# A change to a kernel

A Trainium2 kernel in Tile for eight cores. Each change is traced through the code before it is run; then its result is given, and at the end why.

## The inputs

From the reference program:

~~~python
kernel_name = 'mk_xattn_ffn_d1_seqx_r4_8b2873'
~~~

The reference program's inputs, by name, type and shape, before any split over the cores:

~~~text
x: bfloat16 [32, 128, 256]
ctx_768: bfloat16 [32, 128, 192]
L0_xattn_Wq: bfloat16 [256, 256]
L0_xattn_bq: bfloat16 [256]
L0_xattn_Wk: bfloat16 [192, 256]
L0_xattn_bk: bfloat16 [256]
L0_xattn_Wv: bfloat16 [192, 256]
L0_xattn_bv: bfloat16 [256]
L0_xattn_Wo: bfloat16 [256, 256]
L0_xattn_bo: bfloat16 [256]
L0_ffn_clip_x: bfloat16 [1]
L0_ffn_clip_down: bfloat16 [1]
L0_ffn_w_gate: bfloat16 [704, 256]
L0_ffn_w_up: bfloat16 [704, 256]
L0_ffn_w_down: bfloat16 [256, 704]
~~~

## The kernel

This version passes the check below.

~~~python
import numpy as np
from concourse.libnrt import get_dma_mask_from_physical, logical_to_physical_core_id
import concourse.tile as tile
from concourse import bass, mybir
F32 = mybir.dt.float32
BF16 = mybir.dt.bfloat16
I8 = mybir.dt.int8
AF = mybir.ActivationFunctionType
OP = mybir.AluOpType
AX = mybir.AxisListType
ET = mybir.EngineType
GROUPS = [list(range(8))]
B, T, C, CK, H, D, I = 4, 128, 256, 192, 16, 16, 704
NT = B * T
IR = I // 8
HR = C // 8
ITILES = [(t, 128) for t in range(5)] + [(5, 64)]
MAGIC = 12582912.0
EPS = 1e-5
def input_shard_spec():
    ax = ("core_a", "core_b", "hbm")
    return {
        "x": (ax, None, None),
        "ctx_768": (ax, None, None),
        "L0_ffn_w_gate": (ax, None),
        "L0_ffn_w_up": (ax, None),
        "L0_ffn_w_down": (ax, None),
    }
def kernel(tc, ins, outs):
    nc = tc.nc
    out = outs[0]
    from contextlib import ExitStack
    V, A, P, PE = nc.vector, nc.scalar, nc.gpsimd, nc.tensor
    with ExitStack() as es:
        cst = es.enter_context(tc.sbuf_pool(name="cst", bufs=1))
        sb = es.enter_context(tc.sbuf_pool(name="sb", bufs=1))
        wk = es.enter_context(tc.sbuf_pool(name="wk", bufs=3))
        es.enter_context(tc.manual_schedule(engines={ET.PE, ET.Activation, ET.DVE, ET.Pool, ET.SP}))
        xt = [cst.tile([128, 2, C], BF16, name=f"xt{h}") for h in range(2)]
        ct = [cst.tile([128, 2, CK], BF16, name=f"ct{h}") for h in range(2)]
        wq = cst.tile([128, 2, C], BF16, name="wq")
        bq = cst.tile([1, C], BF16, name="bq")
        wk_ = cst.tile([97, 2, C], BF16, name="wk_")
        wv_ = cst.tile([97, 2, C], BF16, name="wv_")
        wo = cst.tile([128, 2, C], BF16, name="wo")
        bo = cst.tile([128, C], BF16, name="bo")
        clips = cst.tile([1, 2], BF16, name="clips")
        wgu = cst.tile([IR, 2, C], BF16, name="wgu")
        wd = cst.tile([HR, I], BF16, name="wd")
        V.memset(bo[:], 0.0)
        A.dma_start(out=ct[0][:], in_=ins["ctx_768"][0:2].rearrange("b q c -> q b c"))
        nc.sync.dma_start(out=xt[0][:], in_=ins["x"][0:2].rearrange("b q c -> q b c"))
        nc.sync.dma_start(out=xt[1][:], in_=ins["x"][2:4].rearrange("b q c -> q b c"))
        A.dma_start(out=wk_[0:96, :, :], in_=ins["L0_xattn_Wk"].rearrange("(t p) n -> p t n", p=96))
        nc.sync.dma_start(out=wk_[96:97, 1, :], in_=ins["L0_xattn_bk"][None, :])
        nc.sync.dma_start(out=wq[:], in_=ins["L0_xattn_Wq"].rearrange("(t p) n -> p t n", p=128))
        nc.sync.dma_start(out=bq[:], in_=ins["L0_xattn_bq"][None, :])
        nc.sync.dma_start(out=wv_[0:96, :, :], in_=ins["L0_xattn_Wv"].rearrange("(t p) n -> p t n", p=96))
        nc.sync.dma_start(out=wv_[96:97, 1, :], in_=ins["L0_xattn_bv"][None, :])
        nc.sync.dma_start(out=ct[1][:], in_=ins["ctx_768"][2:4].rearrange("b q c -> q b c"))
        nc.sync.dma_start(out=wo[:], in_=ins["L0_xattn_Wo"].rearrange("(t p) n -> p t n", p=128))
        nc.sync.dma_start(out=bo[0:1, :], in_=ins["L0_xattn_bo"][None, :])
        A.preload_act_table_set("natural_log_exp_and_others")
        ident = cst.tile([128, 128], BF16, name="ident")
        identf = cst.tile([128, 128], F32, name="identf")
        mask = cst.tile([128, 2], F32, name="mask")
        warm = cst.tile([128, 512], BF16, name="warm")
        eps_t = cst.tile([128, 1], F32, name="eps_t")
        ones_b = cst.tile([1, 256], BF16, name="ones_b")
        ones_k = cst.tile([128, 128], BF16, name="ones_k")
        cT = sb.tile([97, 2, NT], BF16, name="cT")
        Va = sb.tile([128, B, H, D + 1], BF16, name="Va")
        P.memset(ident[:], 0.0)
        P.affine_select(ident[:], ident[:], [[-1, 128]], OP.not_equal, 1.0, 0, 1)
        V.memset(warm[:], 0.0)
        V.memset(cT[96:97, :, :], 1.0)
        V.memset(eps_t[:], EPS)
        V.memset(ones_b[:], 1.0)
        P.memset(ones_k[:], 1.0)
        V.tensor_reduce(
            mask[:], ident[:].rearrange("p (g a e) -> p a g e", g=4, a=2), AX.XY, OP.add
        )
        P.memset(Va[:, :, :, D : D + 1], 1.0)
        P.dma_start(out=wgu[:, 0, :], in_=ins["L0_ffn_w_gate"][:, :])
        P.dma_start(out=wgu[:, 1, :], in_=ins["L0_ffn_w_up"][:, :])
        P.dma_start(out=wd[:], in_=ins["L0_ffn_w_down"][:, :])
        P.dma_start(out=clips[:, 0:1], in_=ins["L0_ffn_clip_x"][None, :])
        P.dma_start(out=clips[:, 1:2], in_=ins["L0_ffn_clip_down"][None, :])
        P.tensor_copy(identf[:], ident[:])
        xn = sb.tile([128, B, C], BF16, name="xn")
        xnT = sb.tile([128, 2, NT], BF16, name="xnT")
        QT = sb.tile([128, 2, NT], BF16, name="QT")
        Km = sb.tile([128, 2, 2, NT], BF16, name="Km")
        st1 = sb.tile([128, B, 6], F32, name="st1")
        mv1 = sb.tile([128, B, 2], F32, name="mv1")
        rs1 = sb.tile([128, B], F32, name="rs1")
        qb = sb.tile([128, 2], F32, name="qb")
        kraw = sb.tile([128, 2, 2 * T], BF16, name="kraw")
        def rstd_of(rs, mv):
            A.activation(rs, mv, AF.Ln, bias=eps_t[:])
            A.activation(rs, rs, AF.Exp, scale=-0.5)
        x1 = sb.tile([128, B, C], F32, name="x1")
        xn2 = sb.tile([128, B, C], F32, name="xn2")
        amx = sb.tile([128, B + 1], F32, name="amx")
        wdq = sb.tile([HR, I], BF16, name="wdq")
        msg = sb.tile([128, 4, IR], BF16, name="msg")
        msgd = sb.tile([128, 6, HR], BF16, name="msgd")
        ev = sb.tile([128, 4, 8, IR], BF16, name="ev")
        evd = sb.tile([128, 8, 6, HR], BF16, name="evd")
        P.memset(msgd[:], 0.0)
        krow = cst.tile([1, 2, 128], F32, name="krow")
        xq = sb.tile([128, 2, NT], BF16, name="xq")
        xq8 = sb.tile([128, 2, NT], I8, name="xq8")
        xTs = sb.tile([128, 2, 2 * T], F32, name="xTs")
        hT = sb.tile([128, 6, NT], BF16, name="hT")
        amh = sb.tile([128, 2, 6], F32, name="amh")
        V.memset(amh[:], 0.0)
        V.memset(hT[64:128, 5, :], 0.0)
        psA = es.enter_context(tc.psum_pool(name="psA", bufs=1))
        if True:
            def ps(shape, dt, name, tag, bufs):
                return psA.tile(shape, dt, name=name, tag=tag, bufs=bufs)
            misc = lambda shape, dt, name: ps(shape, dt, name, "misc", 1)
            def warm_up(n, w, cols=512):
                for _ in range(n):
                    PE.matmul(w[:, 0:cols], lhsT=warm[:, 0:128], rhs=warm[:, 0:cols], start=True, stop=True)
            def ctx_T(h):
                p = misc([96, 2, 2 * T], BF16, "cps")
                for bb in range(2):
                    for kt in range(2):
                        PE.transpose(p[:, kt, bb * T : (bb + 1) * T], ct[h][:, bb, kt * 96 : (kt + 1) * 96], ident[:])
                A.copy(cT[0:96, :, h * 256 : (h + 1) * 256], p[:])
            def k_mm(h, p, t):
                hs = slice(h * 256, (h + 1) * 256)
                cs = slice(t * 128, (t + 1) * 128)
                PE.matmul(p, lhsT=wk_[0:96, 0, cs], rhs=cT[0:96, 0, hs], start=True, stop=False)
                PE.matmul(p, lhsT=wk_[:, 1, cs], rhs=cT[:, 1, hs], start=False, stop=True)
            def k_evac(h, p, t, par, act):
                o = Km[:, t, par, h * 256 : (h + 1) * 256]
                if act:
                    A.activation(o, p, AF.Copy, scale=mask[:, par : par + 1])
                else:
                    V.tensor_scalar(o, p, mask[:, par : par + 1], None, OP.mult)
            def v_mm(h):
                p = misc([128, 2, C], F32, "vps")
                for bb in range(2):
                    ts = slice((2 * h + bb) * T, (2 * h + bb + 1) * T)
                    PE.matmul(p[:, bb, :], lhsT=cT[0:96, 0, ts], rhs=wv_[0:96, 0, :], start=True, stop=False)
                    PE.matmul(p[:, bb, :], lhsT=cT[:, 1, ts], rhs=wv_[:, 1, :], start=False, stop=True)
                A.copy(Va[:, 2 * h : 2 * h + 2, :, 0:D], p[:].rearrange("p b (h d) -> p b h d", d=D))
            def ln1_stats(h, bb):
                V.bn_stats(st1[:, 2 * h + bb, :], xt[h][:, bb, :])
                V.bn_aggr(mv1[:, 2 * h + bb, :], st1[:, 2 * h + bb, :])
            def ln1_rstd(h):
                rstd_of(rs1[:, 2 * h : 2 * h + 2], mv1[:, 2 * h : 2 * h + 2, 1])
            def x_T(h, p, kt):
                for bb in range(2):
                    PE.transpose(p[:, bb * T : (bb + 1) * T], xn[:, 2 * h + bb, kt * 128 : (kt + 1) * 128], ident[:])
            def q_bias():
                p = ps([128, 2], F32, "qbp", "ST", 3)
                for t in range(2):
                    PE.matmul(p[:, t : t + 1], lhsT=bq[:, t * 128 : (t + 1) * 128], rhs=ones_b[:, 0:1], start=True, stop=True)
                V.tensor_scalar(qb[:], p[:], 0.25, None, OP.mult)
            def q_mm(h, p, t):
                hs = slice(h * 256, (h + 1) * 256)
                cs = slice(t * 128, (t + 1) * 128)
                for kt in range(2):
                    PE.matmul(p, lhsT=wq[:, kt, cs], rhs=xnT[:, kt, hs], start=kt == 0, stop=kt == 1)
            U = {}
            def rows(u):
                b, r = divmod(u, 4)
                return slice(b * T, (b + 1) * T), slice(32 * r, 32 * r + 32)
            def scores(us, ut):
                mms = [[], []]
                for u in us:
                    U[u] = {"S": ps([128, 4, T], F32, "S", "S", 2)}
                for u in ut:
                    U[u]["ST"] = ps([128, 4, T], F32, "ST", "ST", 3)
                for t in range(2):
                    for u in us:
                        ts, rs_ = rows(u)
                        mms[t].append((U[u]["S"][:, 2 * t : 2 * t + 2, :], QT[rs_, t, ts], Km[rs_, t, :, ts], dict(start=True, stop=True)))
                    for j in (2 * t, 2 * t + 1):
                        for u in ut:
                            ts, rs_ = rows(u)
                            mms[t].append((
                                U[u]["ST"][:, j, :], Km[rs_, j // 2, j % 2, ts], QT[rs_, j // 2, ts],
                                dict(start=j == 0, stop=False, skip_group_check=True),
                            ))
                for o, l, r_, kw in mms[0] + mms[1]:
                    PE.matmul(o, lhsT=l, rhs=r_, **kw)
            def S_max(u):
                m = wk.tile([128, 4], BF16, name="m", bufs=4)
                V.tensor_reduce(m[:], U[u]["S"][:], AX.X, OP.max, negate=True)
                U[u]["m"] = m
            def m_mm(u):
                ST, m = U[u]["ST"], U[u]["m"]
                for j in range(4):
                    PE.matmul(
                        ST[:, j, :], lhsT=m[:, j : j + 1].to_broadcast([128, 128]), rhs=ident[:],
                        start=False, stop=True, skip_group_check=True,
                    )
            def exp(u):
                PT = wk.tile([128, 4, T], BF16, name="PT", bufs=4)
                A.activation(PT[:], U[u]["ST"][:], AF.Exp)
                U[u]["PT"] = PT
            O, X = {}, {}
            def PV(u):
                b, r = divmod(u, 4)
                if r == 0:
                    O[b] = ps([128, H, D + 1], F32, "O", "O", 2)
                for j in range(4):
                    h = 8 * (j // 2) + 2 * r + (j % 2)
                    PE.matmul(O[b][:, h, :], lhsT=U[u]["PT"][:, j, :], rhs=Va[:, b, h, :], start=True, stop=True)
            def c1_rec(b):
                rec = wk.tile([128, H, 1], F32, name="rec")
                V.reciprocal(rec[:], O[b][:, :, D : D + 1])
                X.setdefault(b, {})["rec"] = rec
            def c1_mul(b):
                On = wk.tile([128, H, D], BF16, name="On")
                V.tensor_tensor(On[:], O[b][:, :, 0:D], X[b]["rec"][:].to_broadcast([128, H, D]), OP.mult)
                X[b]["On"] = On
            def c2(b):
                p = ps([128, 2, T], BF16, "oT_ps", *(("misc", 1) if b < 2 else ("O", 2)))
                oT = wk.tile([128, 2, T], BF16, name="oT")
                On = X[b]["On"][:].rearrange("p h d -> p (h d)")
                for t in range(2):
                    PE.transpose(p[:, t, :], On[:, t * 128 : (t + 1) * 128], ident[:])
                A.copy(oT[:], p[:])
                X[b]["oT"] = oT
            def c3a(b):
                xp = ps([128, C], F32, "xp", *(("misc", 1) if b < 2 else ("S", 2)))
                PE.matmul(xp[:], lhsT=ident[:], rhs=xt[b // 2][:, b % 2, :], start=True, stop=False)
                PE.matmul(xp[:], lhsT=ones_k[:], rhs=bo[:], start=False, stop=False)
                X.setdefault(b, {})["xp"] = xp
            def c3b(b):
                for t in range(2):
                    PE.matmul(X[b]["xp"][:], lhsT=X[b]["oT"][:, t, :], rhs=wo[:, t, :], start=False, stop=t == 1)
            def c4_stats(b):
                X[b]["st"] = wk.tile([128, 6], F32, name="st2")
                V.bn_stats(X[b]["st"][:], x1[:, b, :] if b == 0 else X[b]["xp"][:])
            def c4_aggr(b):
                X[b]["mv"] = wk.tile([128, 2], F32, name="mv2")
                V.bn_aggr(X[b]["mv"][:], X[b]["st"][:])
            def c4_copy(b):
                A.copy(x1[:, b, :], X[b]["xp"][:])
            def c4_rstd(b):
                rs2 = wk.tile([128, 1], F32, name="rs2")
                rstd_of(rs2[:], X[b]["mv"][:, 1:2])
                X[b]["rs"] = rs2
            def c4_nb(b):
                nb2 = wk.tile([128, 1], F32, name="nb2")
                V.tensor_scalar(nb2[:], X[b]["mv"][:, 0:1], -1.0, X[b]["rs"][:], OP.mult, OP.mult)
                X[b]["nb"] = nb2
            def c4_xn2(b):
                P.tensor_scalar(xn2[:, b, :], x1[:, b, :], X[b]["rs"][:], X[b]["nb"][:], OP.mult, OP.add)
            def c4_max(b):
                V.tensor_reduce(amx[:, b : b + 1], xn2[:, b, :], AX.X, OP.max, apply_absolute_value=True)
            W = {}
            am = wk.tile([IR, 3], F32, name="am_w", bufs=1)
            sc = wk.tile([IR, 3], F32, name="sc_w", bufs=1)
            inv = wk.tile([IR, 3], F32, name="inv_w", bufs=1)
            V.memset(am[:], 1.0)
            def w_absmax_gu():
                V.tensor_reduce(am[:, 0:2], wgu[:], AX.X, OP.max, apply_absolute_value=True)
            def w_absmax_d():
                V.tensor_reduce(am[0:HR, 2:3], wd[:], AX.X, OP.max, apply_absolute_value=True)
            def w_scale(c):
                V.tensor_scalar(sc[:, c], am[:, c], 1.0 / 127.0, None, OP.mult)
            def w_inv(c):
                V.reciprocal(inv[:, c], sc[:, c])
            GU, DN = slice(0, 2), slice(2, 3)
            gq = sb.tile([IR, 2, C], BF16, name="gq")
            def w_quant():
                for g in range(2):
                    tmp = wk.tile([IR, C], F32, name="tmp_gu", bufs=2)
                    P.tensor_scalar(tmp[:], wgu[:, g, :], inv[:, g : g + 1], MAGIC, OP.mult, OP.add)
                    P.tensor_scalar(gq[:, g, :], tmp[:], -MAGIC, sc[:, g : g + 1], OP.add, OP.mult)
            def w_quant_d():
                tmp = wk.tile([HR, I], F32, name="tmp_d", bufs=1)
                P.tensor_scalar(tmp[:], wd[:], inv[0:HR, 2:3], MAGIC, OP.mult, OP.add)
                P.tensor_scalar(wdq[:], tmp[:], -MAGIC, sc[0:HR, 2:3], OP.add, OP.mult)
            def w_T():
                p = misc([128, 4, IR], BF16, "wps")
                for g in range(2):
                    for kt in range(2):
                        PE.transpose(p[:, 2 * g + kt, :], gq[:, g, kt * 128 : (kt + 1) * 128], ident[0:IR, 0:IR])
                A.copy(msg[:], p[:])
            def w_Td():
                p = misc([128, 6, HR], BF16, "wpd")
                for t, n in ITILES:
                    PE.transpose(p[0:n, t, :], wdq[:, t * 128 : t * 128 + n], ident[0:HR, 0:HR])
                A.copy(msgd[:, 0:5, :], p[:, 0:5, :])
                A.copy(msgd[0:64, 5, :], p[0:64, 5, :])
            def w_send():
                with tc.collective(replica_groups=GROUPS, shared_outs=[ev[:], evd[:]], sems=2) as cc:
                    r0, r1 = cc.sems
                    inc = cc.remote_dma_broadcast_einops(ev[:], msg[:], remote_sem=r0, repeat="R p g f -> S p g R f")
                    incd = cc.remote_dma_broadcast_einops(evd[:], msgd[:], remote_sem=r1, repeat="R p t f -> S p R t f")
                    cc.wait_inc(r0, inc, acquire=[ev[:]])
                    cc.wait_inc(r1, incd, acquire=[evd[:]])
            def bn1(b):
                V.bn_stats(st1[:, b, :], xt[b // 2][:, b % 2, :])
            def ag1(b):
                V.bn_aggr(mv1[:, b, :], st1[:, b, :])
            def xn1(b):
                V.tensor_scalar(xn[:, b, :], xt[b // 2][:, b % 2, :], mv1[:, b, 0:1], rs1[:, b : b + 1], OP.subtract, OP.mult)
            wps = ps([128, 512], F32, "warmp", "ST", 3)
            warm_up(6, wps)
            cp = [ps([96, 2 * T], BF16, "cps", "O", 2) for _ in range(2)]
            for kt in range(2):
                for bb in range(2):
                    PE.transpose(cp[kt][:, bb * T : (bb + 1) * T], ct[0][:, bb, kt * 96 : (kt + 1) * 96], ident[:])
            warm_up(1, wps)
            ln1_stats(0, 0)
            ln1_stats(0, 1)
            ln1_rstd(0)
            bn1(2)
            A.copy(cT[0:96, 0, 0:256], cp[0][:])
            V.tensor_copy(cT[0:96, 1, 0:256], cp[1][:])
            xn1(0)
            xn1(1)
            bn1(3)
            kp = [ps([128, 2 * T], F32, "kps", "S", 2) for _ in range(2)]
            k_mm(0, kp[0][:], 0)
            xp_ = [ps([128, 2 * T], BF16, "xps", "O", 2) for _ in range(2)]
            x_T(0, xp_[0], 0)
            x_T(0, xp_[1], 1)
            k_mm(0, kp[1][:], 1)
            k_evac(0, kp[0][:], 0, 0, True)
            V.tensor_copy(xnT[:, 0, 0:256], xp_[0][:])
            q_bias()
            A.copy(xnT[:, 1, 0:256], xp_[1][:])
            k_evac(0, kp[0][:], 0, 1, True)
            k_evac(0, kp[1][:], 1, 0, False)
            ag1(2)
            ag1(3)
            k_evac(0, kp[1][:], 1, 1, False)
            qp = [ps([128, 2 * T], F32, "qps", "O", 2), ps([128, 2 * T], F32, "qps2", "O", 2)]
            for t in range(2):
                q_mm(0, qp[t][:], t)
            A.activation(QT[:, 0, 0:256], qp[0][:], AF.Identity, bias=qb[:, 0:1], scale=0.25)
            V.tensor_scalar(QT[:, 1, 0:256], qp[1][:], 0.25, qb[:, 1:2], OP.mult, OP.add)
            ln1_rstd(1)
            xn1(2)
            xn1(3)
            v_mm(0)
            kinv = cst.tile([1, 2], F32, name="kinv")
            def k0():
                A.activation(kinv[:], clips[:], AF.Exp, scale=-1.0)
            def k1():
                V.tensor_scalar(kinv[:], kinv[:], 127.0, 127.0, OP.mult, OP.add)
            def k2():
                V.reciprocal(kinv[:], kinv[:])
            def k3():
                V.tensor_copy(krow[:], kinv[:].unsqueeze(2).to_broadcast([1, 2, 128]))
            def run(tab, u):
                for f, *args in tab.get(u, []):
                    f(*args)
            def k_half1():
                p = ps([128, 2, 2 * T], F32, "kps1", "O", 2)
                for t in range(2):
                    k_mm(1, p[:, t, :], t)
                A.copy(kraw[:], p[:])
            def k_mask():
                for par in range(2):
                    P.tensor_scalar(Km[:, :, par, 256:512], kraw[:], mask[:, par : par + 1], None, OP.mult)
            def x_half1():
                p = ps([128, 2, 2 * T], BF16, "xps1", "O", 2)
                for kt in range(2):
                    x_T(1, p[:, kt, :], kt)
                A.copy(xnT[:, :, 256:512], p[:])
            def q_half1():
                p = misc([128, 2, 2 * T], F32, "qps1")
                for t in range(2):
                    q_mm(1, p[:, t, :], t)
                for t in range(2):
                    A.activation(QT[:, t, 256:512], p[:, t, :], AF.Identity, bias=qb[:, t : t + 1], scale=0.25)
            EARLY = {0: [(ctx_T, 1), (x_half1,)]}
            MID = {1: [(w_scale, DN), (w_inv, DN), (w_quant_d,), (k_mask,)], 2: [(w_scale, GU)]}
            LATE = {
                0: [(q_half1,), (k_half1,), (w_absmax_d,)],
                1: [(v_mm, 1), (w_absmax_gu,), (k0,)],
                2: [(w_inv, GU), (w_quant,), (k1,)],
                3: [(c1_rec, 0), (k2,), (c1_mul, 0), (w_Td,)],
                4: [(c2, 0), (w_T,), (w_send,), (k3,)],
                5: [(c1_rec, 1), (c1_mul, 1), (c3a, 0), (c3b, 0), (c4_copy, 0)],
                6: [(c2, 1)],
                7: [(c1_rec, 2), (c4_stats, 0), (c1_mul, 2), (c4_aggr, 0), (c3a, 1), (c3b, 1), (c4_rstd, 0), (c4_nb, 0), (c4_xn2, 0)],
            }
            scores((0, 1), (0, 1))
            for p in range(8):
                a_, b_ = 2 * p, 2 * p + 1
                S_max(a_)
                run(MID, p)
                S_max(b_)
                run(EARLY, p)
                scores((a_ + 2, b_ + 2) if p < 7 else (), (a_, b_) if p else ())
                m_mm(a_)
                exp(a_)
                m_mm(b_)
                exp(b_)
                if p:
                    PV(a_ - 2)
                    PV(a_ - 1)
                run(LATE, p)
            xT = [ps([128, 2, 2 * T], F32, "xT", "ST", 3) for _ in range(2)]
            def xn2_T(b):
                for t in range(2):
                    PE.transpose(xT[b // 2][:, t, (b % 2) * T : (b % 2 + 1) * T], xn2[:, b, t * 128 : (t + 1) * 128], identf[:])
            def c4_xn2_act(b):
                A.activation(xn2[:, b, :], X[b]["xp"][:], AF.Identity, bias=X[b]["nb"][:], scale=X[b]["rs"][:])
            wps = ps([128, 512], F32, "warmp", "ST", 3)
            PV(14)
            c3a(2)
            c2(2)
            c4_stats(1)
            c4_aggr(1)
            PV(15)
            c3a(3)
            c4_rstd(1)
            c4_copy(1)
            c3b(2)
            c1_rec(3)
            c4_nb(1)
            c1_mul(3)
            c4_xn2(1)
            c4_stats(2)
            c2(3)
            c4_aggr(2)
            xn2_T(0)
            warm_up(2, wps)
            c4_rstd(2)
            c4_max(0)
            c4_nb(2)
            c3b(3)
            warm_up(3, wps)
            c4_xn2_act(2)
            c4_copy(2)
            c4_stats(3)
            xn2_T(1)
            mm = wk.tile([128, 2], F32, name="mm", bufs=1)
            c4_aggr(3)
            c4_rstd(3)
            V.tensor_reduce(mm[:, 0:1], X[3]["xp"][:], AX.X, OP.max)
            V.tensor_reduce(mm[:, 1:2], X[3]["xp"][:], AX.X, OP.min)
            c4_max(1)
            V.tensor_scalar(amx[:, 3:5], mm[:], X[3]["mv"][:, 0:1], X[3]["rs"][:], OP.subtract, OP.mult)
            c4_max(2)
            xn2_T(2)
            warm_up(5, wps)
            c4_nb(3)
        def max_send(am, nm, behind):
            mine = cst.tile([1, 1], F32, name="mine" + nm)
            every = cst.tile([1, 8], F32, name="every" + nm)
            a1 = cst.tile([128, 1], F32, name="a1" + nm)
            V.tensor_reduce(a1[:], am, AX.X, OP.max, apply_absolute_value=True)
            behind()
            p1 = ps([1, 128], F32, "p1", "S", 2)
            PE.transpose(p1[:], a1[:], identf[:])
            V.tensor_reduce(mine[:], p1[:], AX.X, OP.max)
            with tc.collective(replica_groups=GROUPS, shared_outs=[every[:]], sems=1) as cc:
                (recv,) = cc.sems
                inc = cc.remote_dma_broadcast_einops(every[:], mine[:], remote_sem=recv, repeat="R p f -> S p (R f)")
                cc.wait_inc(recv, inc, acquire=[every[:]])
            return every
        def max_scale(every, k, nm):
            p2 = ps([128, 8], F32, "p2", "S", 2)
            PE.matmul(p2[:], lhsT=k, rhs=every[:], start=True, stop=True)
            s = cst.tile([128, 1], F32, name="s" + nm)
            inv = cst.tile([128, 1], F32, name="inv" + nm)
            V.tensor_reduce(s[:], p2[:], AX.X, OP.max)
            V.reciprocal(inv[:], s[:])
            return s, inv
        def behind_x():
            c4_xn2_act(3)
            A.copy(xTs[:], xT[0][:])
            c4_copy(3)
            A.preload_act_table(AF.Silu)
        everyx = max_send(amx[:], "x", behind_x)
        xn2_T(3)
        warm_up(1, wps)
        sx, invx = max_scale(everyx, krow[:, 0, :], "x")
        warm_up(4, wps)
        V.tensor_scalar(xq8[:, :, 0:256], xTs[:], invx[:], None, OP.mult)
        V.tensor_copy(xq[:, :, 0:256], xq8[:, :, 0:256])
        A.activation(xq8[:, :, 256:512], xT[1][:], AF.Copy, scale=invx[:])
        A.copy(xq[:, :, 256:512], xq8[:, :, 256:512])
        hmin = wk.tile([128, NT], BF16, name="hmin", bufs=1)
        if True:
            def h_min(t, n):
                V.tensor_scalar(hmin[0:n, :], hT[0:n, t, :], 1.0, None, OP.mult, OP.min, accum_out=amh[0:n, 1, t : t + 1])
            for t, n in ITILES:
                G = ps([128, NT], F32, "G", *(("S", 2) if t < 3 else ("ST", 3) if t < 5 else ("S", 2)))
                Up = ps([128, NT], F32, "Up", *(("O", 2) if t % 3 < 2 else ("misc", 1)))
                isl = slice(t * 128, t * 128 + n)
                for g, Pt in ((0, G), (1, Up)):
                    for hs in (slice(0, 256), slice(256, 512)) if t == 0 else (slice(0, 512),):
                        for kt in range(2):
                            PE.matmul(
                                Pt[0:n, hs], lhsT=ev[:, 2 * g + kt, :, :].rearrange("p r f -> p (r f)")[:, isl],
                                rhs=xq[:, kt, hs], start=kt == 0, stop=kt == 1,
                            )
                sg = wk.tile([128, NT], F32, name="sg")
                A.activation(sg[0:n, :], G[0:n, :], AF.Silu, scale=sx[0:n, :])
                V.tensor_tensor_reduce(
                    hT[0:n, t, :], Up[0:n, :], sg[0:n, :], sx[0:n, :], -3.0e38, OP.mult, OP.max, accum_out=amh[0:n, 0, t : t + 1]
                )
                if t:
                    h_min(t - 1, 128)
            h_min(5, 64)
        ot = sb.tile([128, B, C], BF16, name="ot")
        every = sb.tile([128, 8, B, C], BF16, name="every")
        hq8 = sb.tile([128, 6, NT], I8, name="hq8")
        hq = sb.tile([128, 6, NT], BF16, name="hq")
        if True:
            wps = ps([128, 512], F32, "warmp", "S", 2)
            warm_up(7, wps)
            everyh = max_send(amh[:].rearrange("p a t -> p (a t)"), "h", lambda: None)
            warm_up(3, wps)
            sh, invh = max_scale(everyh, krow[:, 1, :], "h")
            warm_up(6, wps)
            yps = []
            for b in range(B):
                ts = slice(b * T, (b + 1) * T)
                V.tensor_scalar(hq8[:, :, ts], hT[:, :, ts], invh[:], None, OP.mult)
                A.copy(hq[:, 0:4, ts], hq8[:, 0:4, ts])
                P.tensor_copy(hq[:, 4:6, ts], hq8[:, 4:6, ts])
                yp = ps([128, C], F32, "yp", *(("O", 2) if b < 2 else ("misc", 1) if b == 2 else ("ST", 3)))
                for t, n in ITILES:
                    PE.matmul(yp[:], lhsT=hq[0:n, t, ts], rhs=evd[0:n, :, t, :], start=t == 0, stop=t == 5)
                yps.append(yp)
            for b in range(B):
                V.scalar_tensor_tensor(ot[:, b, :], yps[b][:], sh[:], x1[:, b, :], OP.mult, OP.add)
            out_b = out.rearrange("(r b) q c -> b q r c", b=B)
            with tc.collective(replica_groups=GROUPS, shared_outs=[every[:]], sems=B) as cc:
                for arm in tc.SwitchCoreId([ET.Pool, ET.SP, ET.Activation], n=128):
                    r = arm.logical % 8
                    phys = [logical_to_physical_core_id(arm.logical - r + k, arm.node_id_4) for k in range(8)]
                    masks = [get_dma_mask_from_physical(p, phys[0]) for p in phys]
                    if r == 0:
                        cc.wait_entry_barrier(synchronizes=[])
                    for b in range(B):
                        if r:
                            cc.remote_dma(
                                every[:, r, b, :], ot[:, b, :], remote_sem=cc.sems[b],
                                pid=phys[0] % 8, routing_id=arm.pa.rid, dma_engine_mask=masks[r],
                            )
                        else:
                            inc = sum(bin(m).count("1") for m in masks[1:])
                            cc.wait_inc(cc.sems[b], inc, acquire=[every[:, :, b, :]])
                            A.dma_start(out=out[b], in_=ot[:, b, :])
                            nc.sync.dma_start(out=out_b[b][:, 1:8, :], in_=every[:, 1:8, b, :])
~~~

## The check

Each version is built for the chip and then run in the instruction-level simulator with its race detector on. The run must end, and the outputs must be finite and agree with the reference within bounds. A version can fail by a data race, a semaphore race, a deadlock, NaN or inf, wrong values, a read of memory that it has not written, or a refusal by the build. The simulator fills memory that was never written with NaN and refuses most reads of bytes that still belong to an earlier tile. Tile gives a tile its slot at its first write; tiles of one tag take their slots in the order in which the code first writes them, while other ready work may be reordered; a deadlock over slots is found when the kernel is built. The race detector takes semaphore waits and drains, with what follows from them, as order. Queue order serves between TensorE's matmuls and transposes, except in the row-tile case below; on another engine it does not order a compute instruction's write after an earlier compute instruction's read, whatever the distance. It also counts as data races, when nothing orders them, two engines on one PSUM bank and 32-partition quadrant, reads included; two matmuls from different row tiles of one tiling mode into one bank and quadrant; and two Pool instructions in which different Q7 cores both read or both write the same 16 partitions, the cores being counted from each operand's start partition. A wait on an engine's compute instruction covers its earlier compute instructions. Most reads of SBUF or PSUM bytes last written under another tensor's name are refused, padding included.

## Change 1, to the kernel above

~~~diff
--- before.py
+++ after.py
@@ -250,7 +250,7 @@
                 X[b]["rs"] = rs2
             def c4_nb(b):
                 nb2 = wk.tile([128, 1], F32, name="nb2")
-                V.tensor_scalar(nb2[:], X[b]["mv"][:, 0:1], -1.0, X[b]["rs"][:], OP.mult, OP.mult)
+                P.tensor_scalar(nb2[:], X[b]["mv"][:, 0:1], -1.0, X[b]["rs"][:], OP.mult, OP.mult)
                 X[b]["nb"] = nb2
             def c4_xn2(b):
                 P.tensor_scalar(xn2[:, b, :], x1[:, b, :], X[b]["rs"][:], X[b]["nb"][:], OP.mult, OP.add)
@@ -362,9 +362,10 @@
                 for t in range(2):
                     k_mm(1, p[:, t, :], t)
                 A.copy(kraw[:], p[:])
-            def k_mask():
+            def k_mask(b):
                 for par in range(2):
-                    P.tensor_scalar(Km[:, :, par, 256:512], kraw[:], mask[:, par : par + 1], None, OP.mult)
+                    ts, hs = slice(b * T, (b + 1) * T), slice((b - 2) * T, (b - 1) * T)
+                    P.tensor_scalar(Km[:, :, par, ts], kraw[:, :, hs], mask[:, par : par + 1], None, OP.mult)
             def x_half1():
                 p = ps([128, 2, 2 * T], BF16, "xps1", "O", 2)
                 for kt in range(2):
@@ -377,14 +378,14 @@
                 for t in range(2):
                     A.activation(QT[:, t, 256:512], p[:, t, :], AF.Identity, bias=qb[:, t : t + 1], scale=0.25)
             EARLY = {0: [(ctx_T, 1), (x_half1,)]}
-            MID = {1: [(w_scale, DN), (w_inv, DN), (w_quant_d,), (k_mask,)], 2: [(w_scale, GU)]}
+            MID = {1: [(w_scale, DN), (w_inv, DN), (w_quant_d,), (k_mask, 2)], 2: [(w_scale, GU)]}
             LATE = {
                 0: [(q_half1,), (k_half1,), (w_absmax_d,)],
-                1: [(v_mm, 1), (w_absmax_gu,), (k0,)],
-                2: [(w_inv, GU), (w_quant,), (k1,)],
-                3: [(c1_rec, 0), (k2,), (c1_mul, 0), (w_Td,)],
-                4: [(c2, 0), (w_T,), (w_send,), (k3,)],
-                5: [(c1_rec, 1), (c1_mul, 1), (c3a, 0), (c3b, 0), (c4_copy, 0)],
+                1: [(v_mm, 1), (w_absmax_gu,)],
+                2: [(w_inv, GU), (w_quant,), (k_mask, 3), (w_Td,), (k0,)],
+                3: [(c1_rec, 0), (k1,), (c1_mul, 0), (w_T,), (w_send,)],
+                4: [(c2, 0), (k2,)],
+                5: [(c1_rec, 1), (c1_mul, 1), (c3a, 0), (c3b, 0), (c4_copy, 0), (k3,)],
                 6: [(c2, 1)],
                 7: [(c1_rec, 2), (c4_stats, 0), (c1_mul, 2), (c4_aggr, 0), (c3a, 1), (c3b, 1), (c4_rstd, 0), (c4_nb, 0), (c4_xn2, 0)],
             }
@@ -414,42 +415,42 @@
             PV(14)
             c3a(2)
             c2(2)
+            PV(15)
+            c1_rec(3)
             c4_stats(1)
-            c4_aggr(1)
-            PV(15)
             c3a(3)
-            c4_rstd(1)
             c4_copy(1)
             c3b(2)
-            c1_rec(3)
+            c1_mul(3)
+            c4_aggr(1)
+            c2(3)
+            c4_rstd(1)
+            xn2_T(0)
+            c4_stats(2)
+            warm_up(1, wps)
+            c4_max(0)
+            c4_aggr(2)
+            c3b(3)
             c4_nb(1)
-            c1_mul(3)
             c4_xn2(1)
-            c4_stats(2)
-            c2(3)
-            c4_aggr(2)
-            xn2_T(0)
-            warm_up(2, wps)
             c4_rstd(2)
-            c4_max(0)
+            warm_up(3, wps)
             c4_nb(2)
-            c3b(3)
-            warm_up(3, wps)
+            c4_stats(3)
             c4_xn2_act(2)
-            c4_copy(2)
-            c4_stats(3)
             xn2_T(1)
             mm = wk.tile([128, 2], F32, name="mm", bufs=1)
             c4_aggr(3)
             c4_rstd(3)
+            c4_nb(3)
             V.tensor_reduce(mm[:, 0:1], X[3]["xp"][:], AX.X, OP.max)
+            c4_max(1)
             V.tensor_reduce(mm[:, 1:2], X[3]["xp"][:], AX.X, OP.min)
-            c4_max(1)
+            c4_max(2)
             V.tensor_scalar(amx[:, 3:5], mm[:], X[3]["mv"][:, 0:1], X[3]["rs"][:], OP.subtract, OP.mult)
-            c4_max(2)
             xn2_T(2)
+            c4_copy(2)
             warm_up(5, wps)
-            c4_nb(3)
         def max_send(am, nm, behind):
             mine = cst.tile([1, 1], F32, name="mine" + nm)
             every = cst.tile([1, 8], F32, name="every" + nm)
~~~

### Trace

1. The diff, hunk by hunk.
   - `c4_nb`: engine V becomes P. It touches `nb2` (tag "nb2", 3 slots), `mv2` and `rs2`.
   - `k_mask(b)`: one batch of `Km` and `kraw` per call, instead of columns 256:512 at once.
   - Tables: `(k_mask, 2)` stays in MID 1 and `(k_mask, 3)` goes to LATE 2. `w_Td` moves from LATE 3 to 2, and `w_T` and `w_send` from LATE 4 to 3. `k0`..`k3` each move one unit later. The "misc" tag (1 slot) sees a new order.
   - Tail: PV(15), `c1_rec(3)`, `c4_stats`, `c4_aggr`, `c4_max`, `c4_nb(3)` and `c4_copy(2)` are reordered, with one warm-up matmul fewer. Tags "S", "O", "ST", "misc" and the small wk tags are touched.

2. `P.tensor_scalar(nb2[:], X[b]["mv"][:, 0:1], -1.0, X[b]["rs"][:], OP.mult, OP.mult)`. Is it legal on GpSimd, which the Trainium skill says cannot touch PSUM? `mv2`, `rs2` and `nb2` are all wk tiles in SBUF, F32, [128,1] views. The form immediate-then-pointer already appears on P in `w_quant` (`-MAGIC, sc[:, g : g + 1]`). Legal.

3. New Pool neighbours: `c4_nb(0)` then `c4_xn2(0)` reads `nb2` as a pointer scalar. Can another Q7 core have written those partitions? Both instructions start at partition 0 and cover 128, so core k writes and reads 16k..16k+15 in both. The read after write is on a Tile tile, and Tile generates the semaphore for it. For b = 2 and 3 the reader is ScalarE in `c4_xn2_act`, a cross-engine edge that Tile also tracks. The value is -mean*rstd, unchanged.

4. Slots of `nb2`: writes in order b = 0, 1, 2, 3. The fourth takes the slot of b = 0, whose only reader is `c4_xn2(0)` in LATE 7, earlier in Pool order. `rs2` and `mv2` likewise: b = 3 needs b = 0's readers `c4_nb(0)` and `c4_xn2(0)`, both already issued when `c4_aggr(3)` and `c4_rstd(3)` come. No cycle.

5. `k_mask`: for b = 2, `ts` = 256:384 and `hs` = 0:128; for b = 3, `ts` = 384:512 and `hs` = 128:256. Out `Km[:, :, par, ts]` is [128,2,128] and in `kraw[:, :, hs]` is [128,2,128]. Two batches times two `par` values cover every element of the old write. `kraw` is written by `k_half1` in LATE 0, before MID 1.

6. Does `k_mask(3)` come too late? Scores at step p build S for units 2p+2 and 2p+3. Unit 8 (b = 2) is first scored at p = 3, after MID 1. Unit 12 (b = 3) is first scored at p = 5, after LATE 2. ST for unit 12 comes at p = 6. Every read follows its writer in code order, so Tile gives it a wait and nothing reads NaN. Units 8..11 read only 256:384, so splitting leaves no unwritten bytes in their path.

7. Pool order: `w_quant_d`, `k_mask(2)`, `w_quant`, `k_mask(3)`, then the send. `w_quant` needs `inv` columns 0:2 from `w_inv` GU, first in LATE 2; that V instruction needs `w_scale` GU in MID 2, and `w_absmax_gu` in LATE 1. All precede. `tmp_gu` has two slots, both consumed on Pool in order.

8. Tag "misc", one slot. New first-write order in the loop: `cps` for half 1 (EARLY 0), `qps1`, `vps`, `wpd` (LATE 2), `wps` (LATE 3), `oT_ps` 0 (LATE 4), `xp` 0 (LATE 5), `oT_ps` 1, `xp` 1 (LATE 7). Does any need a release that comes later in code? `wpd` is emptied by two `A.copy` lines in `w_Td`, `wps` by `A.copy(msg[:], p[:])`, and `oT_ps` by `A.copy(oT[:], p[:])`; each stands in the function that fills the tile. `xp` 0 ends at `c4_copy(0)`, since `c4_stats(0)` reads `x1`. No slot cycle.

9. `w_Td` in LATE 2 reads `wdq`, written by `w_quant_d` in MID 1; `w_T` in LATE 3 reads `gq`, from LATE 2. `msgd` was memset at the start, and the copies cover tiles 0..4 and rows 0:64 of tile 5; the memset supplies the rest. `w_send` still follows both copies, so `msg` and `msgd` are complete. Its two semaphores and increments are untouched. Where the collective's waits are queued is not printed, but each core sends before its own waits.

10. `k0`..`k3`: ScalarE exp in LATE 2, V in LATE 3, 4, 5. Order is kept: kinv is written, transformed, inverted, copied. `krow` is first read by `max_scale`, after the loop. `clips` comes from two early Pool DMAs. Closed.

11. Tail, tag "O". O[3] begins at PV(12), p = 7. `c2(2)` takes a slot after O[2]'s last reader `c1_mul(2)` (LATE 7). In the new order PV(15), `c1_rec(3)`, `c1_mul(3)`, then `c2(3)`: `On` for 3 exists, and a slot is free after `A.copy(oT[:], p[:])` of b = 2 or after `c1_mul(3)`. `c1_rec(3)` follows PV(15), so all 16 heads are written.

12. Tail, tag "S". `xp` 2 and `xp` 3 take the two slots after `S_max(14)` and `S_max(15)`. `p1` in `max_send` then needs one back. `c4_copy(2)` moved after `xn2_T(2)`, yet still before `max_send`, and `c4_xn2_act(2)` and `c4_stats(2)` also precede. If the slot were `xp` 3's, its last readers are in `behind()`, before the transpose to `p1`. Either way the release is earlier in code.

13. Tag "ST": first writes are `xT[0]` at `xn2_T(0)`, `warmp` at `warm_up(1, wps)`, `xT[1]` at `xn2_T(2)`. This is the old sequence, with three slots.

14. Data order in the tail. `c4_stats(2)` follows `c3b(2)`; `c4_stats(3)` follows `c3b(3)`, which follows `c2(3)`. `c4_aggr(1)`, `c4_rstd(1)`, `c4_nb(1)`, `c4_xn2(1)` keep their order, and `c4_copy(1)` precedes `c4_xn2(1)`, which reads `x1`. `c4_max(1)` follows `c4_xn2(1)`; `c4_max(2)` follows `c4_xn2_act(2)`; both precede the reduction of `amx`. `c4_nb(3)` follows `c4_rstd(3)` and precedes `c4_xn2_act(3)`. `x1[2]` is only needed by the final `ot`.

15. Bank conflict: `xp` 1 is read by V (`c4_stats(1)`) then A (`c4_copy(1)`), now nearly adjacent. The Trainium skill says reads against reads in one bank and quadrant collide. Tile's bank tracker serializes any same-bank pair of two engines within a tensor, so the copy waits for the stats. The same covers `xp` 2 (stats against `c4_xn2_act(2)` and `c4_copy(2)`) and `xp` 3 (mm reductions against `behind_x`).

16. Engine cycles: every cross-engine edge found runs from earlier to later code, and the manual schedule keeps code order per engine, so no ring forms. Activation tables: the last Ln/Exp, `c4_rstd(3)`, still precedes the Silu preload.

17. Weighing: no fault was found. The riskiest new access is the scores' read of `Km` 384:512 at p = 5, closed by `(k_mask, 3)` in LATE 2. The forecast is a pass.

Verdict before the run: it passes the check (chance of passing: 91 in 100).

### Result

The version passed the check.

## Why change 1 passed

A near version deadlocked:

~~~text
concourse.bass_interp.DeadlockException: Deadlock detected!
Tile wps_765 (needed by I-766, InstMatmult from kernel.py::287) is waiting for a slot of tag 'S' of pool 'psA' (bufs=2); all of that tag's slots are held by xp_690, xp_706.
If the tiles on a line above must be live at the same time, raise bufs= for their tag or give some of them another tag.
Core 0, ins I-767, InstMatmult from kernel.py::287 deadlocked waiting for instruction I-766, InstMatmult from kernel.py::287 to start in instruction I-767
Core 0, ins I-768, InstMatmult from kernel.py::287 deadlocked waiting for instruction I-767, InstMatmult from kernel.py::287 to start in instruction I-768
[cut]
~~~

From that version to this one:

~~~diff
--- before.py
+++ after.py
@@ -282,5 +282,5 @@
                 P.tensor_scalar(wdq[:], tmp[:], -MAGIC, sc[0:HR, 2:3], OP.add, OP.mult)
             def w_T():
-                p = ps([128, 4, IR], BF16, "wps", "S", 2)
+                p = misc([128, 4, IR], BF16, "wps")
                 for g in range(2):
                     for kt in range(2):
@@ -363,9 +363,8 @@
                     k_mm(1, p[:, t, :], t)
                 A.copy(kraw[:], p[:])
-            def k_mask():
-                for b in range(2):
-                    for par in range(2):
-                        ts, hs = slice((2 + b) * T, (3 + b) * T), slice(b * T, (b + 1) * T)
-                        P.tensor_scalar(Km[:, :, par, ts], kraw[:, :, hs], mask[:, par : par + 1], None, OP.mult)
+            def k_mask(b):
+                for par in range(2):
+                    ts, hs = slice(b * T, (b + 1) * T), slice((b - 2) * T, (b - 1) * T)
+                    P.tensor_scalar(Km[:, :, par, ts], kraw[:, :, hs], mask[:, par : par + 1], None, OP.mult)
             def x_half1():
                 p = ps([128, 2, 2 * T], BF16, "xps1", "O", 2)
@@ -380,10 +379,10 @@
                     A.activation(QT[:, t, 256:512], p[:, t, :], AF.Identity, bias=qb[:, t : t + 1], scale=0.25)
             EARLY = {0: [(ctx_T, 1), (x_half1,)]}
-            MID = {1: [(w_scale, DN), (w_inv, DN), (w_quant_d,), (k_mask,)], 2: [(w_scale, GU)]}
+            MID = {1: [(w_scale, DN), (w_inv, DN), (w_quant_d,), (k_mask, 2)], 2: [(w_scale, GU)]}
             LATE = {
                 0: [(q_half1,), (k_half1,), (w_absmax_d,)],
                 1: [(v_mm, 1), (w_absmax_gu,)],
-                2: [(w_inv, GU), (w_quant,), (k0,)],
-                3: [(c1_rec, 0), (k1,), (c1_mul, 0), (w_Td,)],
+                2: [(w_inv, GU), (w_quant,), (k_mask, 3), (w_Td,), (k0,)],
+                3: [(c1_rec, 0), (k1,), (c1_mul, 0), (w_T,), (w_send,)],
                 4: [(c2, 0), (k2,)],
                 5: [(c1_rec, 1), (c1_mul, 1), (c3a, 0), (c3b, 0), (c4_copy, 0), (k3,)],
@@ -451,6 +450,4 @@
             V.tensor_scalar(amx[:, 3:5], mm[:], X[3]["mv"][:, 0:1], X[3]["rs"][:], OP.subtract, OP.mult)
             xn2_T(2)
-            w_T()
-            w_send()
             c4_copy(2)
             warm_up(5, wps)
~~~

The riskiest point is the slot order of the PSUM tags once `w_T` moves. In the passing version `w_T` takes its tile with `misc([128, 4, IR], BF16, "wps")` and is called in LATE 3. By then `wpd` has been emptied by the two `A.copy` lines of `w_Td` in LATE 2, and the next user, `oT_ps` of `c2(0)`, comes after `A.copy(msg[:], p[:])`. The one "misc" slot is released each time by code that stands before the next tile's first write.

The near version took `"wps", "S", 2` and called `w_T()` in the tail, after `xn2_T(2)` and before `c4_copy(2)`. Its message says that tag 'S' with bufs=2 was held by `xp_690` and `xp_706`. These are `xp` 2 and `xp` 3, since `c3a` gives tag "S" only to b = 2 and 3. `xp` 2 is still read by `c4_copy(2)`, which stands after `w_T()`; `xp` 3 is read by `c4_xn2_act(3)` and `c4_copy(3)` in `behind_x`, later still. The ScalarE evacuation `A.copy(msg[:], p[:])` is queued before those reads and waits for the transposes, which wait for the slot. Here the next "S" tile is `p1`, written after `behind()`, so both releases come first.

The split `k_mask` is also in time: batch 3 is written in LATE 2, and unit 12 is first scored at p = 5.

On a chip. No chip run of this version is shown, and a pass in the simulator leaves that open.

The trace in hindsight. The forecast was right. Steps 8 and 12 decided it: "misc" is freed before each reuse, and both `xp` tiles are read before `p1`. Step 14 is true in "`c4_copy(1)` precedes `c4_xn2(1)`, which reads `x1`": the tail has `c4_copy(1)` before `c4_xn2(1)`, so it holds. Step 13 is true: "first writes are `xT[0]` at `xn2_T(0)`, `warmp` at `warm_up(1, wps)`, `xT[1]` at `xn2_T(2)`. This is the old sequence": only the count of the warm-up changed, from 2 to 1, so the sequence holds too. Step 9 left the queueing of the collective's waits open; `cc.wait_inc` by default holds no engine, and the pass agrees.

To carry over. When a PSUM tile's use is moved in a manual schedule, list its tag's tiles in first-write order and check that every access, read or write, releasing the needed slot stands before the new write, on engines that do not first wait for it.
